# A change to a kernel

A Trainium2 kernel in raw Bass. Each change is traced through the code before it is run; then its result is given, and at the end why.

## The inputs

From the reference program:

~~~python
kernel_name = 'mk_xattn_seq_d2_seqx_r8_fb2a8a'
~~~

The reference program's inputs, by name, type and shape:

~~~text
x: float32 [128, 64, 128]
ctx_1024: float32 [128, 64, 128]
mask_BxS2_ik0: int32 [128, 64]
L0_xattn_Wq: float32 [128, 128]
L0_xattn_bq: float32 [128]
L0_xattn_Wk: float32 [128, 128]
L0_xattn_bk: float32 [128]
L0_xattn_Wv: float32 [128, 128]
L0_xattn_bv: float32 [128]
L0_xattn_gamma: float32 [128]
L0_xattn_beta: float32 [128]
L1_xattn_sa_wq: float32 [128, 128]
L1_xattn_sa_bq: float32 [128]
L1_xattn_sa_wk: float32 [128, 128]
L1_xattn_sa_bk: float32 [128]
L1_xattn_sa_wv: float32 [128, 128]
L1_xattn_sa_bv: float32 [128]
L1_xattn_sa_wo: float32 [128, 128]
L1_xattn_sa_bo: float32 [128]
L1_xattn_ca_wq: float32 [128, 128]
L1_xattn_ca_bq: float32 [128]
L1_xattn_ca_wk: float32 [128, 128]
L1_xattn_ca_bk: float32 [128]
L1_xattn_ca_wv: float32 [128, 128]
L1_xattn_ca_bv: float32 [128]
L1_xattn_ca_wo: float32 [128, 128]
L1_xattn_ca_bo: float32 [128]
L1_xattn_ff_w1: float32 [128, 512]
L1_xattn_ff_b1: float32 [512]
L1_xattn_ff_w2: float32 [512, 128]
L1_xattn_ff_b2: float32 [128]
L1_xattn_ln1_g: float32 [128]
L1_xattn_ln1_b: float32 [128]
L1_xattn_ln2_g: float32 [128]
L1_xattn_ln2_b: float32 [128]
L1_xattn_ln3_g: float32 [128]
L1_xattn_ln3_b: float32 [128]
~~~

## The kernel

This version passes the check below. Parts that the changes do not touch are left out, as marked.

~~~python
from contextlib import ExitStack
import numpy as np
import concourse.bass as bass
from concourse import mybir
F32 = mybir.dt.float32
ALU = mybir.AluOpType
ACT = mybir.ActivationFunctionType
AX = mybir.AxisListType
B, S, D, H, FF = 128, 64, 128, 16, 512
DH = D // H
P = 128
TILES = B * S // P
LAYERS = 3
G = LAYERS * TILES
HALF = H // 2
PAIRS = HALF // 2
VC = 2 * DH
EPS = 1e-5
SCALE = float(1.0 / np.sqrt(np.float32(DH)))
SLOTS = 4
FCH = FF // P
GROUP = 4
GROUPS = TILES // GROUP
SELF, CROSS = 1, 2
# ... lines 25 to 31 left out
    def value(self, k=0):
        return self.n + k if self.r is None else self.r * self.stride + (self.n + k)
    def rounds(self, k=0):
        n = (self.n - k) // self.stride
        return 16 * n if self.r is None else self.r * 16 + 16 * n
    @property
    def layer(self):
        return self.n // TILES
# ... lines 40 to 45 left out
def due(count):
    return not isinstance(count, int) or count >= 1
def walk_tiles(eng, step, before, after):
    for n in range(-before, 2 * SLOTS):
        step(At(n, SLOTS))
    for layer in range(LAYERS):
        first, last = layer * TILES + 2 * SLOTS, (layer + 1) * TILES - 2 * SLOTS
        with eng.Fori(0, (last - first) // SLOTS) as r:
            for k in range(SLOTS):
                step(At(first + k, SLOTS, r))
        end = G + after if layer == LAYERS - 1 else (layer + 1) * TILES + 2 * SLOTS
        for n in range(last, end):
            step(At(n, SLOTS))
def walk_groups(eng, step, before, after):
    for n in range(-before, 4):
        step(At(n, 2))
    with eng.Fori(0, (GROUPS - 8) // 2) as r:
        for k in range(2):
            step(At(4 + k, 2, r))
    for n in range(GROUPS - 4, GROUPS + after):
        step(At(n, 2))
def exists(g):
    return 0 <= g.n < G
def group_exists(j):
    return 0 <= j.n < GROUPS
def build(nc, a, out, mid):
    ctx = ExitStack()
    with ctx:
        def sb(name, shape, dt=F32):
            return ctx.enter_context(nc.sbuf_tensor(name, shape, dt))
        def bank(name):
            return ctx.enter_context(nc.psum_tensor(name, [P, 512], F32))
        def sem(name):
            return ctx.enter_context(nc.semaphore(name))
        ident = sb("ident", [P, P])
        head_mask = sb("head_mask", [P, H])
        neg_half = sb("neg_half", [P, GROUP])
        w_q = sb("w_q", [P, LAYERS, D])
        w_k = sb("w_k", [P, LAYERS, D])
        w_v = sb("w_v", [P, LAYERS, D])
        w_o = sb("w_o", [P, LAYERS, D])
        b_q = sb("b_q", [P, LAYERS])
        b_k = sb("b_k", [P, LAYERS])
        b_v = sb("b_v", [P, LAYERS, H // 2, DH])
        b_o = sb("b_o", [P, LAYERS, D])
        ln_g = sb("ln_g", [P, LAYERS + 1, D])
        ln_b = sb("ln_b", [P, LAYERS + 1, D])
        w_1 = sb("w_1", [P, FF])
        b_1 = sb("b_1", [P, FCH])
        w_2 = sb("w_2", [P, FCH, D])
        b_2 = sb("b_2", [P, D])
        mask_i = sb("mask_i", [P, TILES], mybir.dt.int32)
# ... lines 98 to 101 left out
        x_res = sb("x_res", [P, SLOTS, D])
        xcT = sb("xcT", [P, SLOTS, 2, P])
        QT = sb("QT", [P, SLOTS, P])
        KT = sb("KT", [P, SLOTS, P])
        Kx = sb("Kx", [P, 2, 2, H, S])
        v_sum = sb("v_sum", [P, 2, H // 2, DH])
        Vx = sb("Vx", [P, SLOTS, 2, H // 2, 2, VC])
        row_max = sb("row_max", [P, 2, H])
        shifted = sb("shifted", [P, 2, 2, HALF, S])
        probs = sb("probs", [P, 2, 2, HALF * S])
        PT = sb("PT", [P, 2, 2, PAIRS, P])
        OT = sb("OT", [P, 2, 2, P])
        inv_sum = sb("inv_sum", [P, 2, H])
        attn = sb("attn", [P, 2, H, DH])
        attnT = sb("attnT", [P, 2, P])
        y_x = sb("y_x", [P, D])
        z = sb("z", [P, SLOTS, D])
        stats = sb("stats", [P, 6])
        mean_var = sb("mean_var", [P, SLOTS, 2])
# ... lines 121 to 138 left out
        proj_bank = bank("proj_bank")
        score_bank = [bank("score_bank0"), bank("score_bank1")]
        pt_bank = [bank("pt_bank0"), bank("pt_bank1")]
        ot_bank = bank("ot_bank")
        tail_bank = bank("tail_bank")
        loaded = sem("loaded")
        consts_zero = sem("consts_zero")
        consts_band = sem("consts_band")
        consts_set = sem("consts_set")
        mask_cast = sem("mask_cast")
        mask_set = sem("mask_set")
        v_zeroed = sem("v_zeroed")
        v_ones = sem("v_ones")
        x_loaded = [sem(f"x_loaded{s}") for s in range(SLOTS)]
        c_loaded = [sem(f"c_loaded{s}") for s in range(SLOTS)]
        res_loaded = [sem(f"res_loaded{s}") for s in range(SLOTS)]
# ... lines 155 to 157 left out
        projected = sem("projected")
        k_ready = sem("k_ready")
        q_ready = sem("q_ready")
        v_added = sem("v_added")
        v_ready = sem("v_ready")
        k_spread = sem("k_spread")
        scored = [sem("scored0"), sem("scored1")]
# ... lines 165 to 169 left out
        pv_done = sem("pv_done")
# ... lines 171 to 175 left out
        attn_copied = sem("attn_copied")
        y_done = sem("y_done")
        tail_free = sem("tail_free")
        z_ready = sem("z_ready")
        stats_ready = sem("stats_ready")
        mean_ready = sem("mean_ready")
        var_ready = sem("var_ready")
# ... lines 183 to 212 left out
        def column(v, n):
            return v.rearrange("(c p) -> p c", p=n)
        def row(v):
            return v.rearrange("(a n) -> a n", a=1).to_broadcast([P, v.shape[0]])
        L1 = "L1_xattn_"
        kinds = ["L0_xattn_W", L1 + "sa_w", L1 + "ca_w"]
        biases = ["L0_xattn_b", L1 + "sa_b", L1 + "ca_b"]
        loads = []
        for n in range(LAYERS):
            loads += [(w_q[:, n, :], a[kinds[n] + "q"]), (w_k[:, n, :], a[kinds[n] + "k"]),
                      (w_v[:, n, :], a[kinds[n] + "v"]),
                      (b_q[:, n:n + 1], column(a[biases[n] + "q"], P)),
                      (b_k[:, n:n + 1], column(a[biases[n] + "k"], P))]
            for e in range(2):
                of_heads = a[biases[n] + "v"].rearrange("(c e d) -> e c d", e=2, d=DH)[e:e + 1, :, :]
                loads.append((b_v[e * S:(e + 1) * S, n, :, :], of_heads.to_broadcast([S, H // 2, DH])))
            if n:
                loads += [(w_o[:, n, :], a[kinds[n] + "o"]), (b_o[:, n, :], row(a[biases[n] + "o"]))]
        for n, (g, b) in enumerate([("L0_xattn_gamma", "L0_xattn_beta")] +
                                   [(L1 + f"ln{i}_g", L1 + f"ln{i}_b") for i in (1, 2, 3)]):
            loads += [(ln_g[:, n, :], row(a[g])), (ln_b[:, n, :], row(a[b]))]
        loads += [(w_1[:, :], a[L1 + "ff_w1"]), (b_1[:, :], column(a[L1 + "ff_b1"], P)),
                  (w_2[:, :, :], a[L1 + "ff_w2"].rearrange("(c p) n -> p c n", p=P)),
                  (b_2[:, :], row(a[L1 + "ff_b2"])),
                  (mask_i[:, :], a["mask_BxS2_ik0"].rearrange("(t b) s -> (b s) t", b=P // S))]
        LOADED = 16 * len(loads)
        @block.sync
        def _(sp):
            def weights_loaded(g):
                if g.r is not None:
                    sp.wait_ge(loaded, LOADED)
            def load_inputs(g):
                weights_loaded(g)
                if due(g.value(1 - SLOTS)):
                    sp.wait_ge(in_transposed, g.value(1 - SLOTS))
                src, tile = x_t if g.layer == 0 else mid_t[g.layer - 1], g.value(-g.layer * TILES)
                sp.dma_start(x_in[:, g.slot, :], tile_of(src, tile)).then_inc(x_loaded[g.slot], 16)
                if g.layer != SELF:
                    sp.dma_start(c_in[:, g.slot, :], tile_of(c_t, tile)).then_inc(c_loaded[g.slot], 16)
            def load_residual(g):
                weights_loaded(g)
                if due(g.value(1 - SLOTS)):
                    sp.wait_ge(z_ready, g.value(1 - SLOTS))
                src, tile = x_t if g.layer == 0 else mid_t[g.layer - 1], g.value(-g.layer * TILES)
                sp.dma_start(x_res[:, g.slot, :], tile_of(src, tile)).then_inc(res_loaded[g.slot], 16)
# ... lines 258 to 262 left out
            def step(i):
                if exists(i + 6):
                    load_inputs(i + 6)
                if exists(i):
                    load_residual(i)
                if exists(i - 3):
                    store(i - 3)
            with nc.allow_non_contiguous_dma(reason="biases and the mask, once"):
                for dst, src in loads:
                    sp.dma_start(dst, src).then_inc(loaded, 16)
            walk_tiles(sp, step, 6, 3)
            def load_group(j):
                weights_loaded(j)
                if due(j.value(-1)):
                    sp.wait_ge(f_z_ready, j.value(-1))
                sp.dma_start(f_in[:, j.par, :, :], group_of(mid_t[2], j.value())).then_inc(f_loaded[j.par], 16)
            def store_group(j):
# ... lines 280 to 293 left out
        def _(pe):
            def transpose_inputs(g):
                pe.wait_ge(x_loaded[g.slot], g.rounds(-SLOTS))
                if g.layer != SELF:
                    pe.wait_ge(c_loaded[g.slot], g.rounds(-SLOTS + (TILES if g.layer == CROSS else 0)))
                if due(g.value()):
                    pe.wait_ge(in_copied, g.value())
                last = nc.tensor.transpose(in_bank[:, 0:P], x_in[:, g.slot, :], ident[:, :])
                if g.layer != SELF:
                    last = nc.tensor.transpose(in_bank[:, P:2 * P], c_in[:, g.slot, :], ident[:, :])
                last.then_inc(in_transposed, 1)
            def project(g):
                kv = 0 if g.layer == SELF else 1
                pe.wait_ge(in_copied, g.value(1))
                if due(g.value()):
                    pe.wait_ge(v_ready, g.value())
                q_src, kv_src = xcT[:, g.slot, 0, :], xcT[:, g.slot, kv, :]
                nc.tensor.matmul(proj_bank[:, P:2 * P], w_k[:, g.layer, :], kv_src, start=True, stop=True)
                nc.tensor.matmul(proj_bank[:, 0:P], w_q[:, g.layer, :], q_src, start=True, stop=True)
                for b in range(2):
                    for e in range(2):
                        heads = w_v[:, g.layer, :].rearrange("p (c e d) -> p e c d", e=2, d=DH)[:, e, :, :]
                        last = nc.tensor.matmul(proj_bank[e * S:(e + 1) * S, 2 * P + b * S:2 * P + (b + 1) * S],
                                                kv_src[:, b * S:(b + 1) * S], heads, start=True, stop=True)
                last.then_inc(projected, 1)
            def score(g, h):
                pe.wait_ge(q_ready, g.value(1))
                pe.wait_ge(k_spread, g.value(1))
                if due(g.value()):
                    pe.wait_ge(shift_ready[h], g.value())
                for b in range(2):
                    last = nc.tensor.matmul(score_bank[h][b * S:(b + 1) * S, :],
                                            QT[:, g.slot, b * S:(b + 1) * S],
                                            Kx[:, g.par, b, h * HALF:(h + 1) * HALF, :],
                                            start=True, stop=True)
                last.then_inc(scored[h], 1)
            def transpose_probs(g, h):
                pe.wait_ge(exp_ready[h], g.value(1))
                if due(g.value()):
                    pe.wait_ge(pt_copied[h], g.value())
                for c in range(PAIRS):
                    last = nc.tensor.transpose(pt_bank[h][:, c * P:(c + 1) * P],
                                               probs[:, g.par, h, c * P:(c + 1) * P], ident[:, :])
                last.then_inc(probs_transposed[h], 1)
            def weigh_values(g, h):
                pe.wait_ge(pt_copied[h], g.value(1))
                if h == 0:
                    pe.wait_ge(v_ready, g.value(1))
                    if due(g.value()):
                        pe.wait_ge(ot_copied, g.value())
                for b in range(2):
                    for c in range(PAIRS):
                        last = nc.tensor.matmul(
                            ot_bank[32 * c:32 * c + 32, h * P + b * S:h * P + (b + 1) * S],
                            Vx[:, g.slot, b, h * PAIRS + c, :, :],
                            PT[:, g.par, h, c, b * S:(b + 1) * S], start=True, stop=True)
                if h == 1:
                    last.then_inc(pv_done, 1)
            def transpose_back(g):
                pe.wait_ge(ot_copied, g.value(1))
                if due(g.value()):
                    pe.wait_ge(tail_free, g.value())
                for h in range(2):
                    last = nc.tensor.transpose(tail_bank[:, h * P:(h + 1) * P], OT[:, g.par, h, :],
                                               ident[:, :])
                last.then_inc(o_back, 1)
            def transpose_attn(g):
                pe.wait_ge(attn_ready, g.value(1 - TILES))
                nc.tensor.transpose(tail_bank[:, 2 * P:3 * P], attn[:, g.par, :, :], ident[:, :])\
                    .then_inc(attn_transposed, 1)
            def project_out(g):
                pe.wait_ge(attn_copied, g.value(1 - TILES))
                nc.tensor.matmul(tail_bank[:, 3 * P:4 * P], attnT[:, g.par, :], w_o[:, g.layer, :],
                                 start=True, stop=True).then_inc(y_done, 1)
            def step(i):
                if exists(i):
                    transpose_probs(i, 0)
                if exists(i - 1):
                    transpose_back(i - 1)
                if exists(i):
                    transpose_probs(i, 1)
                if exists(i + 1):
                    score(i + 1, 0)
                if exists(i + 3):
                    project(i + 3)
                if exists(i - 1) and (i - 1).layer:
                    transpose_attn(i - 1)
                if exists(i):
                    weigh_values(i, 0)
                if exists(i + 1):
                    score(i + 1, 1)
                if exists(i - 1) and (i - 1).layer:
                    project_out(i - 1)
                if exists(i):
                    weigh_values(i, 1)
                if exists(i + 4):
                    transpose_inputs(i + 4)
            pe.wait_ge(consts_set, 2)
            pe.wait_ge(loaded, LOADED)
            walk_tiles(pe, step, 4, 1)
            hid_bank = score_bank + pt_bank
# ... lines 395 to 421 left out
            def group_step(j):
# ... lines 423 to 426 left out
                if group_exists(j):
                    down(j)
            pe.wait_ge(norm_ready, G)
            walk_groups(pe, group_step, 1, 0)
        @block.scalar
        def _(act):
            def copy_inputs(g):
                n = 1 if g.layer == SELF else 2
                act.wait_ge(in_transposed, g.value(1))
                if due(g.value(1 - SLOTS)):
                    act.wait_ge(projected, g.value(1 - SLOTS))
                nc.scalar.activation(xcT[:, g.slot, 0:n, :].rearrange("p n t -> p (n t)"),
                                     in_bank[:, 0:n * P], ACT.Copy).then_inc(in_copied, 1)
            def exponentials(g, h):
                if g.layer == 0:
                    act.wait_ge(mask_set, 1)
                act.wait_ge(shift_ready[h], g.value(1))
                if due(g.value(-1)):
                    act.wait_ge(probs_transposed[h], g.value(-1))
                if g.layer:
                    scale = SCALE
                elif g.r is None:
                    scale = row_scale[:, g.n:g.n + 1]
                else:
                    scale = row_scale[:, bass.ds(g.value(), 1)]
                nc.scalar.activation(probs[:, g.par, h, :],
                                     shifted[:, g.par, h, :, :].rearrange("p h k -> p (h k)"),
                                     ACT.Exp, scale=scale).then_inc(exp_ready[h], 1)
            def copy_pt(g, h):
                act.wait_ge(probs_transposed[h], g.value(1))
                if due(g.value(-1)):
                    act.wait_ge(pv_done, g.value(-1))
                nc.scalar.activation(PT[:, g.par, h, :, :].rearrange("p c q -> p (c q)"),
                                     pt_bank[h][:, :], ACT.Copy).then_inc(pt_copied[h], 1)
            def copy_ot(g):
                act.wait_ge(pv_done, g.value(1))
                if due(g.value(-1)):
                    act.wait_ge(o_back, g.value(-1))
                nc.scalar.activation(OT[:, g.par, :, :].rearrange("p h q -> p (h q)"),
                                     ot_bank[:, 0:2 * P], ACT.Copy).then_inc(ot_copied, 1)
# ... lines 467 to 472 left out
            def step(i):
                if exists(i):
                    copy_pt(i, 0)
                    copy_pt(i, 1)
                if exists(i - 1) and (i - 1).layer:
                    copy_attn(i - 1)
                if exists(i + 1):
                    exponentials(i + 1, 0)
                if exists(i + 4):
                    copy_inputs(i + 4)
                if exists(i):
                    copy_ot(i)
                if exists(i + 1):
                    exponentials(i + 1, 1)
            walk_tiles(act, step, 4, 1)
            hid_bank = score_bank + pt_bank
            def group_step(j):
# ... lines 490 to 502 left out
            walk_groups(act, group_step, 1, 0)
        @block.vector
        def _(dve):
            def take_projections(g):
                dve.wait_ge(projected, g.value(1))
                if due(g.value(1 - SLOTS)):
                    dve.wait_ge(k_spread, g.value(1 - SLOTS))
                first = g.layer == 0
                nc.vector.tensor_scalar(KT[:, g.slot, :], proj_bank[:, P:2 * P],
                                        b_k[:, g.layer:g.layer + 1], 0.0 if first else None,
                                        ALU.add, ALU.max if first else ALU.bypass).then_inc(k_ready, 1)
                if due(g.value(1 - SLOTS)):
                    dve.wait_ge(scored[1], g.value(1 - SLOTS))
                nc.vector.tensor_scalar(QT[:, g.slot, :], proj_bank[:, 0:P],
                                        b_q[:, g.layer:g.layer + 1], 0.0 if first else None,
                                        ALU.add, ALU.max if first else ALU.bypass).then_inc(q_ready, 1)
                if due(g.value(1 - SLOTS)):
                    dve.wait_ge(pv_done, g.value(1 - SLOTS))
                v_psum = proj_bank[:, 2 * P:3 * P].rearrange("p (b c d) -> p b c d", b=2, d=DH)
                if first:
                    bias = b_v[:, 0, :, :].unsqueeze(1).to_broadcast([P, 2, H // 2, DH])
                    if due(g.value()):
                        dve.wait_ge(v_ready, g.value())
                    nc.vector.tensor_tensor(v_sum[:, :, :, :], v_psum, bias, ALU.add).then_inc(v_added, 1)
                    dve.wait_ge(v_added, g.value(1))
                for e in range(2):
                    rows = slice(e * S, (e + 1) * S)
                    dst = Vx[rows, g.slot, :, :, e, 0:DH]
                    if first:
                        last = nc.vector.tensor_scalar(dst, v_sum[rows, :, :, :], 0.0, None, ALU.max)
                    else:
                        bias = b_v[rows, g.layer, :, :].unsqueeze(1).to_broadcast([S, 2, H // 2, DH])
                        last = nc.vector.tensor_tensor(dst, v_psum[rows, :, :, :], bias, ALU.add)
                last.then_inc(v_ready, 1)
            def maxima(g, h):
                dve.wait_ge(scored[h], g.value(1))
                nc.vector.tensor_reduce(row_max[:, g.par, h * HALF:(h + 1) * HALF],
                                        score_bank[h][:, :].rearrange("p (h k) -> p h k", k=S),
                                        AX.X, ALU.max).then_inc(max_ready[h], 1)
            def shift(g, h):
                dve.wait_ge(max_ready[h], g.value(1))
                if due(g.value(-1)):
                    dve.wait_ge(exp_ready[h], g.value(-1))
                top = row_max[:, g.par, h * HALF:(h + 1) * HALF].unsqueeze(2).to_broadcast([P, HALF, S])
                nc.vector.tensor_tensor(shifted[:, g.par, h, :, :],
                                        score_bank[h][:, :].rearrange("p (h k) -> p h k", k=S),
                                        top, ALU.subtract).then_inc(shift_ready[h], 1)
# ... lines 550 to 554 left out
            def normalise(g):
                dve.wait_ge(inv_ready, g.value(1))
                inv = inv_sum[:, g.par, :].unsqueeze(2).to_broadcast([P, H, DH])
                if g.layer:
                    if due(g.value(-1 - TILES)):
                        dve.wait_ge(attn_transposed, g.value(-1 - TILES))
                nc.vector.tensor_tensor(attn[:, g.par, :, :], tail_view()[:, :, 0:DH], inv, ALU.mult)\
                    .then_inc(attn_ready if g.layer else tail_free, 1)
            def residual(g):
                dve.wait_ge(res_loaded[g.slot], g.rounds(-SLOTS))
                if due(g.value(1 - SLOTS)):
                    dve.wait_ge(norm_ready, g.value(1 - SLOTS))
                if g.layer == 0:
                    dve.wait_ge(tail_free, g.value(1))
                    nc.vector.tensor_tensor(z[:, g.slot, :], attn[:, g.par, :, :].rearrange("p h d -> p (h d)"),
                                            x_res[:, g.slot, :], ALU.add).then_inc(z_ready, 1)
                else:
                    dve.wait_ge(y_done, g.value(1 - TILES))
                    nc.vector.tensor_tensor(y_x[:, :], tail_bank[:, 3 * P:4 * P], x_res[:, g.slot, :],
                                            ALU.add).then_inc(tail_free, 1)
                    dve.wait_ge(tail_free, g.value(1))
                    nc.vector.tensor_tensor(z[:, g.slot, :], y_x[:, :], b_o[:, g.layer, :],
                                            ALU.add).then_inc(z_ready, 1)
            def moments(g):
                dve.wait_ge(z_ready, g.value(1))
                nc.vector.bn_stats(stats[:, :], z[:, g.slot, :]).then_inc(stats_ready, 1)
                dve.wait_ge(v_ones, 2)
                dve.wait_ge(stats_ready, g.value(1))
                nc.vector.bn_aggr(mean_var[:, g.slot, :], stats[:, :]).then_inc(mean_ready, 1)
                dve.wait_ge(mean_ready, g.value(1))
                nc.vector.tensor_scalar(var_eps[:, g.slot:g.slot + 1], mean_var[:, g.slot, 1:2], EPS, None,
                                        ALU.add).then_inc(var_ready, 1)
# ... lines 587 to 591 left out
                                        rstd[:, g.slot:g.slot + 1], ALU.subtract, ALU.mult)\
                    .then_inc(norm_ready, 1)
            def step(i):
                if exists(i - 1):
                    invert(i - 1)
                if exists(i - 2):
                    layer_norm(i - 2)
                if exists(i - 1):
                    normalise(i - 1)
                if exists(i + 1):
                    maxima(i + 1, 0)
                if exists(i + 3):
                    take_projections(i + 3)
                if exists(i + 1):
                    shift(i + 1, 0)
                if exists(i + 1):
                    maxima(i + 1, 1)
                if exists(i - 1):
                    residual(i - 1)
                if exists(i + 1):
                    shift(i + 1, 1)
                if exists(i - 1):
                    moments(i - 1)
            nc.vector.memset(Vx[:, :, :, :, :, :].rearrange("p s b c e v -> p (s b c e v)"), 0.0)\
                .then_inc(v_zeroed, 1)
            dve.wait_ge(v_zeroed, 1)
            for e in range(2):
                nc.vector.memset(Vx[e * S:(e + 1) * S, :, :, :, e, DH:DH + 1]
                                 .rearrange("p s b c v -> p (s b c v)"), 1.0).then_inc(v_ones, 1)
            dve.wait_ge(loaded, LOADED)
            nc.vector.tensor_copy(mask_f[:, :], mask_i[:, :]).then_inc(mask_cast, 1)
            dve.wait_ge(mask_cast, 1)
            nc.vector.tensor_scalar(row_scale[:, :], mask_f[:, :], 0.0, SCALE, ALU.not_equal, ALU.mult)\
# ... lines 625 to 676 left out
        def _(pool):
            def spread_keys(g):
                pool.wait_ge(k_ready, g.value(1))
                if due(g.value(-1)):
                    pool.wait_ge(scored[1], g.value(-1))
                for b in range(2):
                    keys = KT[:, g.slot, b * S:(b + 1) * S].unsqueeze(1).to_broadcast([P, H, S])
                    only = head_mask[:, :].unsqueeze(2).to_broadcast([P, H, S])
                    last = nc.gpsimd.tensor_tensor(Kx[:, g.par, b, :, :], keys, only, ALU.mult)
                last.then_inc(k_spread, 1)
            def root(g):
                pool.wait_ge(var_ready, g.value(1))
                if due(g.value(1 - SLOTS)):
                    pool.wait_ge(norm_ready, g.value(1 - SLOTS))
                nc.gpsimd.tensor_tensor(rstd[:, g.slot:g.slot + 1], var_eps[:, g.slot:g.slot + 1],
                                        neg_half[:, 0:1], ALU.pow).then_inc(rstd_ready, 1)
            def scale(g):
                pool.wait_ge(norm_ready, g.value(1))
                if due(g.value()):
                    pool.wait_ge(out_ready, g.value())
                nc.gpsimd.tensor_tensor(scaled[:, :], normed[:, g.slot, :], ln_g[:, g.layer, :], ALU.mult)\
                    .then_inc(gamma_done, 1)
                if due(g.rounds()):
                    pool.wait_ge(stored[g.slot], g.rounds())
                pool.wait_ge(gamma_done, g.value(1))
                nc.gpsimd.tensor_tensor(x_out[:, g.slot, :], scaled[:, :], ln_b[:, g.layer, :], ALU.add)\
                    .then_inc(out_ready, 1)
            def step(i):
                if exists(i + 2):
                    spread_keys(i + 2)
                if exists(i - 2):
                    scale(i - 2)
                if exists(i - 1):
                    root(i - 1)
            nc.gpsimd.memset(ident[:, :], 0.0).then_inc(consts_zero, 1)
            nc.gpsimd.memset(head_mask[:, :], 1.0).then_inc(consts_zero, 1)
            nc.gpsimd.memset(neg_half[:, :], -0.5).then_inc(consts_zero, 1)
            pool.wait_ge(consts_zero, 3)
            nc.gpsimd.affine_select(out=ident[:, :], in_=ident[:, :], compare_op=ALU.not_equal, fill=1.0,
                                    base=0, pattern=[[-1, P]], channel_multiplier=1).then_inc(consts_set, 1)
            nc.gpsimd.affine_select(out=head_mask[:, :], in_=head_mask[:, :], compare_op=ALU.is_ge, fill=0.0,
                                    base=0, pattern=[[-DH, H]], channel_multiplier=1).then_inc(consts_band, 1)
            pool.wait_ge(consts_band, 1)
            nc.gpsimd.affine_select(out=head_mask[:, :], in_=head_mask[:, :], compare_op=ALU.is_ge, fill=0.0,
                                    base=DH - 1, pattern=[[DH, H]], channel_multiplier=-1)\
                .then_inc(consts_set, 1)
            pool.wait_ge(consts_set, 2)
            pool.wait_ge(loaded, LOADED)
            walk_tiles(pool, step, 3, 2)
            def group_root(j):
                pool.wait_ge(f_var_ready, j.value(1))
                if due(j.value(-1)):
                    pool.wait_ge(f_norm_ready, j.value(-1))
                nc.gpsimd.tensor_tensor(f_rstd[:, j.par, :], f_ve[:, j.par, :], neg_half[:, :], ALU.pow)\
                    .then_inc(f_rstd_ready, 1)
# ... lines 732 to 750 left out
def kernel(**inputs):
# ... lines 752 to 755 left out
    for name, value in inputs.items():
# ... lines 757 to 760 left out
        args[name] = nc.dram_tensor(name, v.shape, mybir.dt.from_np(v.dtype), kind="ExternalInput").ap()
    out = nc.dram_tensor("out", (B * S, D), F32, kind="ExternalOutput").ap()
    mid = [nc.dram_tensor(f"layer{n}_out", (B * S, D), F32, kind="Internal").ap() for n in range(LAYERS)]
# ... lines 764 to 767 left out
~~~

## The check

Each version is built for the chip and then run in the instruction-level simulator with its race detector on. The run must end, and the outputs must be finite and agree with the reference within bounds. A version can fail by a data race, a semaphore race, a deadlock, NaN or inf, wrong values, a read of memory that it has not written, or a refusal by the build. The simulator fills memory that was never written with NaN and refuses most reads of bytes that still belong to an earlier tile. The race detector takes semaphore waits and drains, with what follows from them, as order. Queue order serves between TensorE's matmuls and transposes, except in the row-tile case below; on another engine it does not order a compute instruction's write after an earlier compute instruction's read, whatever the distance. It also counts as data races, when nothing orders them, two engines on one PSUM bank and 32-partition quadrant, reads included; two matmuls from different row tiles of one tiling mode into one bank and quadrant; and two Pool instructions in which different Q7 cores both read or both write the same 16 partitions, the cores being counted from each operand's start partition. A wait on an engine's compute instruction covers its earlier compute instructions. Most reads of SBUF or PSUM bytes last written under another tensor's name are refused, padding included.

## Change 1, to the kernel above

~~~diff
--- before.py
+++ after.py
@@ -78,7 +78,8 @@
         def sem(name):
             return ctx.enter_context(nc.semaphore(name))
         ident = sb("ident", [P, P])
-        head_mask = sb("head_mask", [P, H])
+        head_mask = sb("head_mask", [P, 2, HALF])
+        own_head = sb("own_head", [P, HALF])
         neg_half = sb("neg_half", [P, GROUP])
         w_q = sb("w_q", [P, LAYERS, D])
         w_k = sb("w_k", [P, LAYERS, D])
@@ -86,7 +87,8 @@
         w_o = sb("w_o", [P, LAYERS, D])
         b_q = sb("b_q", [P, LAYERS])
         b_k = sb("b_k", [P, LAYERS])
-        b_v = sb("b_v", [P, LAYERS, H // 2, DH])
+        b_v = sb("b_v", [1, LAYERS, D])
+        ones_row = sb("ones_row", [1, S])
         b_o = sb("b_o", [P, LAYERS, D])
         ln_g = sb("ln_g", [P, LAYERS + 1, D])
         ln_b = sb("ln_b", [P, LAYERS + 1, D])
@@ -103,8 +105,7 @@
         xcT = sb("xcT", [P, SLOTS, 2, P])
         QT = sb("QT", [P, SLOTS, P])
         KT = sb("KT", [P, SLOTS, P])
-        Kx = sb("Kx", [P, 2, 2, H, S])
-        v_sum = sb("v_sum", [P, 2, H // 2, DH])
+        Kx = sb("Kx", [P, 2, 2, HALF, S])
         Vx = sb("Vx", [P, SLOTS, 2, H // 2, 2, VC])
         row_max = sb("row_max", [P, 2, H])
         shifted = sb("shifted", [P, 2, 2, HALF, S])
@@ -114,7 +115,7 @@
         inv_sum = sb("inv_sum", [P, 2, H])
         attn = sb("attn", [P, 2, H, DH])
         attnT = sb("attnT", [P, 2, P])
-        y_x = sb("y_x", [P, D])
+        x_bias = sb("x_bias", [P, SLOTS, D])
         z = sb("z", [P, SLOTS, D])
         stats = sb("stats", [P, 6])
         mean_var = sb("mean_var", [P, SLOTS, 2])
@@ -142,6 +143,8 @@
         ot_bank = bank("ot_bank")
         tail_bank = bank("tail_bank")
         loaded = sem("loaded")
+        loaded_late = sem("loaded_late")
+        mask_loaded = sem("mask_loaded")
         consts_zero = sem("consts_zero")
         consts_band = sem("consts_band")
         consts_set = sem("consts_set")
@@ -158,7 +161,6 @@
         projected = sem("projected")
         k_ready = sem("k_ready")
         q_ready = sem("q_ready")
-        v_added = sem("v_added")
         v_ready = sem("v_ready")
         k_spread = sem("k_spread")
         scored = [sem("scored0"), sem("scored1")]
@@ -176,6 +178,7 @@
         attn_copied = sem("attn_copied")
         y_done = sem("y_done")
         tail_free = sem("tail_free")
+        res_biased = sem("res_biased")
         z_ready = sem("z_ready")
         stats_ready = sem("stats_ready")
         mean_ready = sem("mean_ready")
@@ -217,25 +220,23 @@
         L1 = "L1_xattn_"
         kinds = ["L0_xattn_W", L1 + "sa_w", L1 + "ca_w"]
         biases = ["L0_xattn_b", L1 + "sa_b", L1 + "ca_b"]
-        loads = []
+        first_layer, late = [], [(mask_i[:, :], a["mask_BxS2_ik0"].rearrange("(t b) s -> (b s) t", b=P // S))]
         for n in range(LAYERS):
-            loads += [(w_q[:, n, :], a[kinds[n] + "q"]), (w_k[:, n, :], a[kinds[n] + "k"]),
+            loads = late if n else first_layer
+            loads += [(w_k[:, n, :], a[kinds[n] + "k"]), (w_q[:, n, :], a[kinds[n] + "q"]),
                       (w_v[:, n, :], a[kinds[n] + "v"]),
+                      (b_k[:, n:n + 1], column(a[biases[n] + "k"], P)),
                       (b_q[:, n:n + 1], column(a[biases[n] + "q"], P)),
-                      (b_k[:, n:n + 1], column(a[biases[n] + "k"], P))]
-            for e in range(2):
-                of_heads = a[biases[n] + "v"].rearrange("(c e d) -> e c d", e=2, d=DH)[e:e + 1, :, :]
-                loads.append((b_v[e * S:(e + 1) * S, n, :, :], of_heads.to_broadcast([S, H // 2, DH])))
+                      (b_v[:, n, :], a[biases[n] + "v"].rearrange("(a n) -> a n", a=1))]
             if n:
                 loads += [(w_o[:, n, :], a[kinds[n] + "o"]), (b_o[:, n, :], row(a[biases[n] + "o"]))]
         for n, (g, b) in enumerate([("L0_xattn_gamma", "L0_xattn_beta")] +
                                    [(L1 + f"ln{i}_g", L1 + f"ln{i}_b") for i in (1, 2, 3)]):
-            loads += [(ln_g[:, n, :], row(a[g])), (ln_b[:, n, :], row(a[b]))]
-        loads += [(w_1[:, :], a[L1 + "ff_w1"]), (b_1[:, :], column(a[L1 + "ff_b1"], P)),
-                  (w_2[:, :, :], a[L1 + "ff_w2"].rearrange("(c p) n -> p c n", p=P)),
-                  (b_2[:, :], row(a[L1 + "ff_b2"])),
-                  (mask_i[:, :], a["mask_BxS2_ik0"].rearrange("(t b) s -> (b s) t", b=P // S))]
-        LOADED = 16 * len(loads)
+            late += [(ln_g[:, n, :], row(a[g])), (ln_b[:, n, :], row(a[b]))]
+        late += [(w_1[:, :], a[L1 + "ff_w1"]), (b_1[:, :], column(a[L1 + "ff_b1"], P)),
+                 (w_2[:, :, :], a[L1 + "ff_w2"].rearrange("(c p) n -> p c n", p=P)),
+                 (b_2[:, :], row(a[L1 + "ff_b2"]))]
+        LOADED, LOADED_LATE = 16 * len(first_layer), 16 * len(late)
         @block.sync
         def _(sp):
             def weights_loaded(g):
@@ -263,14 +264,15 @@
             def step(i):
                 if exists(i + 6):
                     load_inputs(i + 6)
-                if exists(i):
-                    load_residual(i)
+                if exists(i + 1):
+                    load_residual(i + 1)
                 if exists(i - 3):
                     store(i - 3)
             with nc.allow_non_contiguous_dma(reason="biases and the mask, once"):
-                for dst, src in loads:
+                load_inputs(At(0, SLOTS))
+                for dst, src in first_layer:
                     sp.dma_start(dst, src).then_inc(loaded, 16)
-            walk_tiles(sp, step, 6, 3)
+            walk_tiles(sp, step, 5, 3)
             def load_group(j):
                 weights_loaded(j)
                 if due(j.value(-1)):
@@ -303,6 +305,8 @@
                     last = nc.tensor.transpose(in_bank[:, P:2 * P], c_in[:, g.slot, :], ident[:, :])
                 last.then_inc(in_transposed, 1)
             def project(g):
+                if g.n == TILES:
+                    pe.wait_ge(loaded_late, LOADED_LATE)
                 kv = 0 if g.layer == SELF else 1
                 pe.wait_ge(in_copied, g.value(1))
                 if due(g.value()):
@@ -310,21 +314,28 @@
                 q_src, kv_src = xcT[:, g.slot, 0, :], xcT[:, g.slot, kv, :]
                 nc.tensor.matmul(proj_bank[:, P:2 * P], w_k[:, g.layer, :], kv_src, start=True, stop=True)
                 nc.tensor.matmul(proj_bank[:, 0:P], w_q[:, g.layer, :], q_src, start=True, stop=True)
+                for e in range(2):
+                    bias = b_v[:, g.layer, :].rearrange("p (c e d) -> p e c d", e=2, d=DH)[:, e, :, :]
+                    nc.tensor.matmul(proj_bank[e * S:(e + 1) * S, 2 * P:3 * P], ones_row[:, :],
+                                     bias.unsqueeze(1).to_broadcast([1, 2, H // 2, DH]),
+                                     start=True, stop=False, skip_group_check=True)
                 for b in range(2):
                     for e in range(2):
                         heads = w_v[:, g.layer, :].rearrange("p (c e d) -> p e c d", e=2, d=DH)[:, e, :, :]
                         last = nc.tensor.matmul(proj_bank[e * S:(e + 1) * S, 2 * P + b * S:2 * P + (b + 1) * S],
-                                                kv_src[:, b * S:(b + 1) * S], heads, start=True, stop=True)
+                                                kv_src[:, b * S:(b + 1) * S], heads, start=False,
+                                                stop=True, skip_group_check=True)
                 last.then_inc(projected, 1)
             def score(g, h):
                 pe.wait_ge(q_ready, g.value(1))
                 pe.wait_ge(k_spread, g.value(1))
                 if due(g.value()):
                     pe.wait_ge(shift_ready[h], g.value())
+                rows = slice(h * HALF * DH, (h + 1) * HALF * DH)
                 for b in range(2):
                     last = nc.tensor.matmul(score_bank[h][b * S:(b + 1) * S, :],
-                                            QT[:, g.slot, b * S:(b + 1) * S],
-                                            Kx[:, g.par, b, h * HALF:(h + 1) * HALF, :],
+                                            QT[rows, g.slot, b * S:(b + 1) * S],
+                                            Kx[rows, g.par, b, :, :],
                                             start=True, stop=True)
                 last.then_inc(scored[h], 1)
             def transpose_probs(g, h):
@@ -351,8 +362,10 @@
                     last.then_inc(pv_done, 1)
             def transpose_back(g):
                 pe.wait_ge(ot_copied, g.value(1))
-                if due(g.value()):
+                if (g - 1).layer == 0 and due(g.value()):
                     pe.wait_ge(tail_free, g.value())
+                elif due(g.value()):
+                    pe.wait_ge(z_ready, g.value())
                 for h in range(2):
                     last = nc.tensor.transpose(tail_bank[:, h * P:(h + 1) * P], OT[:, g.par, h, :],
                                                ident[:, :])
@@ -362,30 +375,32 @@
                 nc.tensor.transpose(tail_bank[:, 2 * P:3 * P], attn[:, g.par, :, :], ident[:, :])\
                     .then_inc(attn_transposed, 1)
             def project_out(g):
+                if g.n == TILES:
+                    pe.wait_ge(loaded_late, LOADED_LATE)
                 pe.wait_ge(attn_copied, g.value(1 - TILES))
                 nc.tensor.matmul(tail_bank[:, 3 * P:4 * P], attnT[:, g.par, :], w_o[:, g.layer, :],
                                  start=True, stop=True).then_inc(y_done, 1)
             def step(i):
-                if exists(i):
-                    transpose_probs(i, 0)
+                if exists(i + 1):
+                    score(i + 1, 0)
                 if exists(i - 1):
                     transpose_back(i - 1)
                 if exists(i):
+                    transpose_probs(i, 0)
+                if exists(i + 1):
+                    score(i + 1, 1)
+                if exists(i):
                     transpose_probs(i, 1)
-                if exists(i + 1):
-                    score(i + 1, 0)
                 if exists(i + 3):
                     project(i + 3)
                 if exists(i - 1) and (i - 1).layer:
                     transpose_attn(i - 1)
                 if exists(i):
                     weigh_values(i, 0)
-                if exists(i + 1):
-                    score(i + 1, 1)
+                if exists(i):
+                    weigh_values(i, 1)
                 if exists(i - 1) and (i - 1).layer:
                     project_out(i - 1)
-                if exists(i):
-                    weigh_values(i, 1)
                 if exists(i + 4):
                     transpose_inputs(i + 4)
             pe.wait_ge(consts_set, 2)
@@ -427,6 +442,7 @@
                 if group_exists(j):
                     down(j)
             pe.wait_ge(norm_ready, G)
+            pe.wait_ge(loaded_late, LOADED_LATE)
             walk_groups(pe, group_step, 1, 0)
         @block.scalar
         def _(act):
@@ -452,6 +468,27 @@
                 nc.scalar.activation(probs[:, g.par, h, :],
                                      shifted[:, g.par, h, :, :].rearrange("p h k -> p (h k)"),
                                      ACT.Exp, scale=scale).then_inc(exp_ready[h], 1)
+            def take_projections(g):
+                if g.n == TILES:
+                    act.wait_ge(loaded_late, LOADED_LATE)
+                func = ACT.Relu if g.layer == 0 else ACT.Identity
+                act.wait_ge(projected, g.value(1))
+                if due(g.value(1 - SLOTS)):
+                    act.wait_ge(k_spread, g.value(1 - SLOTS))
+                nc.scalar.activation(KT[:, g.slot, :], proj_bank[:, P:2 * P], func,
+                                     bias=b_k[:, g.layer:g.layer + 1]).then_inc(k_ready, 1)
+                if due(g.value(1 - SLOTS)):
+                    act.wait_ge(scored[1], g.value(1 - SLOTS))
+                nc.scalar.activation(QT[:, g.slot, :], proj_bank[:, 0:P], func,
+                                     bias=b_q[:, g.layer:g.layer + 1]).then_inc(q_ready, 1)
+                if due(g.value(1 - SLOTS)):
+                    act.wait_ge(pv_done, g.value(1 - SLOTS))
+                for e in range(2):
+                    rows = slice(e * S, (e + 1) * S)
+                    last = nc.scalar.activation(
+                        Vx[rows, g.slot, :, :, e, 0:DH],
+                        proj_bank[rows, 2 * P:3 * P].rearrange("p (b c d) -> p b c d", b=2, d=DH), func)
+                last.then_inc(v_ready, 1)
             def copy_pt(g, h):
                 act.wait_ge(probs_transposed[h], g.value(1))
                 if due(g.value(-1)):
@@ -473,17 +510,24 @@
             def step(i):
                 if exists(i):
                     copy_pt(i, 0)
+                if exists(i + 1):
+                    exponentials(i + 1, 0)
+                if exists(i):
                     copy_pt(i, 1)
                 if exists(i - 1) and (i - 1).layer:
                     copy_attn(i - 1)
-                if exists(i + 1):
-                    exponentials(i + 1, 0)
+                if exists(i + 3):
+                    take_projections(i + 3)
+                if exists(i + 1):
+                    exponentials(i + 1, 1)
+                if exists(i):
+                    copy_ot(i)
                 if exists(i + 4):
                     copy_inputs(i + 4)
-                if exists(i):
-                    copy_ot(i)
-                if exists(i + 1):
-                    exponentials(i + 1, 1)
+            with nc.allow_non_contiguous_dma(reason="biases and the mask, once"):
+                for dst, src in late:
+                    act.dma_start(dst, src).then_inc(loaded_late, 16)
+            act.wait_ge(loaded, LOADED)
             walk_tiles(act, step, 4, 1)
             hid_bank = score_bank + pt_bank
             def group_step(j):
@@ -503,37 +547,6 @@
             walk_groups(act, group_step, 1, 0)
         @block.vector
         def _(dve):
-            def take_projections(g):
-                dve.wait_ge(projected, g.value(1))
-                if due(g.value(1 - SLOTS)):
-                    dve.wait_ge(k_spread, g.value(1 - SLOTS))
-                first = g.layer == 0
-                nc.vector.tensor_scalar(KT[:, g.slot, :], proj_bank[:, P:2 * P],
-                                        b_k[:, g.layer:g.layer + 1], 0.0 if first else None,
-                                        ALU.add, ALU.max if first else ALU.bypass).then_inc(k_ready, 1)
-                if due(g.value(1 - SLOTS)):
-                    dve.wait_ge(scored[1], g.value(1 - SLOTS))
-                nc.vector.tensor_scalar(QT[:, g.slot, :], proj_bank[:, 0:P],
-                                        b_q[:, g.layer:g.layer + 1], 0.0 if first else None,
-                                        ALU.add, ALU.max if first else ALU.bypass).then_inc(q_ready, 1)
-                if due(g.value(1 - SLOTS)):
-                    dve.wait_ge(pv_done, g.value(1 - SLOTS))
-                v_psum = proj_bank[:, 2 * P:3 * P].rearrange("p (b c d) -> p b c d", b=2, d=DH)
-                if first:
-                    bias = b_v[:, 0, :, :].unsqueeze(1).to_broadcast([P, 2, H // 2, DH])
-                    if due(g.value()):
-                        dve.wait_ge(v_ready, g.value())
-                    nc.vector.tensor_tensor(v_sum[:, :, :, :], v_psum, bias, ALU.add).then_inc(v_added, 1)
-                    dve.wait_ge(v_added, g.value(1))
-                for e in range(2):
-                    rows = slice(e * S, (e + 1) * S)
-                    dst = Vx[rows, g.slot, :, :, e, 0:DH]
-                    if first:
-                        last = nc.vector.tensor_scalar(dst, v_sum[rows, :, :, :], 0.0, None, ALU.max)
-                    else:
-                        bias = b_v[rows, g.layer, :, :].unsqueeze(1).to_broadcast([S, 2, H // 2, DH])
-                        last = nc.vector.tensor_tensor(dst, v_psum[rows, :, :, :], bias, ALU.add)
-                last.then_inc(v_ready, 1)
             def maxima(g, h):
                 dve.wait_ge(scored[h], g.value(1))
                 nc.vector.tensor_reduce(row_max[:, g.par, h * HALF:(h + 1) * HALF],
@@ -561,19 +574,17 @@
                 nc.vector.tensor_tensor(attn[:, g.par, :, :], tail_view()[:, :, 0:DH], inv, ALU.mult)\
                     .then_inc(attn_ready if g.layer else tail_free, 1)
             def residual(g):
-                dve.wait_ge(res_loaded[g.slot], g.rounds(-SLOTS))
                 if due(g.value(1 - SLOTS)):
                     dve.wait_ge(norm_ready, g.value(1 - SLOTS))
                 if g.layer == 0:
+                    dve.wait_ge(res_loaded[g.slot], g.rounds(-SLOTS))
                     dve.wait_ge(tail_free, g.value(1))
                     nc.vector.tensor_tensor(z[:, g.slot, :], attn[:, g.par, :, :].rearrange("p h d -> p (h d)"),
                                             x_res[:, g.slot, :], ALU.add).then_inc(z_ready, 1)
                 else:
                     dve.wait_ge(y_done, g.value(1 - TILES))
-                    nc.vector.tensor_tensor(y_x[:, :], tail_bank[:, 3 * P:4 * P], x_res[:, g.slot, :],
-                                            ALU.add).then_inc(tail_free, 1)
-                    dve.wait_ge(tail_free, g.value(1))
-                    nc.vector.tensor_tensor(z[:, g.slot, :], y_x[:, :], b_o[:, g.layer, :],
+                    dve.wait_ge(res_biased, g.value(1 - TILES))
+                    nc.vector.tensor_tensor(z[:, g.slot, :], tail_bank[:, 3 * P:4 * P], x_bias[:, g.slot, :],
                                             ALU.add).then_inc(z_ready, 1)
             def moments(g):
                 dve.wait_ge(z_ready, g.value(1))
@@ -592,24 +603,22 @@
                                         rstd[:, g.slot:g.slot + 1], ALU.subtract, ALU.mult)\
                     .then_inc(norm_ready, 1)
             def step(i):
+                if exists(i + 1):
+                    maxima(i + 1, 0)
                 if exists(i - 1):
                     invert(i - 1)
+                if exists(i + 1):
+                    shift(i + 1, 0)
+                if exists(i - 1):
+                    normalise(i - 1)
                 if exists(i - 2):
                     layer_norm(i - 2)
-                if exists(i - 1):
-                    normalise(i - 1)
-                if exists(i + 1):
-                    maxima(i + 1, 0)
-                if exists(i + 3):
-                    take_projections(i + 3)
-                if exists(i + 1):
-                    shift(i + 1, 0)
                 if exists(i + 1):
                     maxima(i + 1, 1)
+                if exists(i + 1):
+                    shift(i + 1, 1)
                 if exists(i - 1):
                     residual(i - 1)
-                if exists(i + 1):
-                    shift(i + 1, 1)
                 if exists(i - 1):
                     moments(i - 1)
             nc.vector.memset(Vx[:, :, :, :, :, :].rearrange("p s b c e v -> p (s b c e v)"), 0.0)\
@@ -618,7 +627,7 @@
             for e in range(2):
                 nc.vector.memset(Vx[e * S:(e + 1) * S, :, :, :, e, DH:DH + 1]
                                  .rearrange("p s b c v -> p (s b c v)"), 1.0).then_inc(v_ones, 1)
-            dve.wait_ge(loaded, LOADED)
+            dve.wait_ge(loaded_late, LOADED_LATE)
             nc.vector.tensor_copy(mask_f[:, :], mask_i[:, :]).then_inc(mask_cast, 1)
             dve.wait_ge(mask_cast, 1)
             nc.vector.tensor_scalar(row_scale[:, :], mask_f[:, :], 0.0, SCALE, ALU.not_equal, ALU.mult)\
@@ -680,9 +689,9 @@
                 if due(g.value(-1)):
                     pool.wait_ge(scored[1], g.value(-1))
                 for b in range(2):
-                    keys = KT[:, g.slot, b * S:(b + 1) * S].unsqueeze(1).to_broadcast([P, H, S])
-                    only = head_mask[:, :].unsqueeze(2).to_broadcast([P, H, S])
-                    last = nc.gpsimd.tensor_tensor(Kx[:, g.par, b, :, :], keys, only, ALU.mult)
+                    keys = KT[:, g.slot, b * S:(b + 1) * S].unsqueeze(1).to_broadcast([P, HALF, S])
+                    own = own_head[:, :].unsqueeze(2).to_broadcast([P, HALF, S])
+                    last = nc.gpsimd.tensor_tensor(Kx[:, g.par, b, :, :], keys, own, ALU.mult)
                 last.then_inc(k_spread, 1)
             def root(g):
                 pool.wait_ge(var_ready, g.value(1))
@@ -690,6 +699,11 @@
                     pool.wait_ge(norm_ready, g.value(1 - SLOTS))
                 nc.gpsimd.tensor_tensor(rstd[:, g.slot:g.slot + 1], var_eps[:, g.slot:g.slot + 1],
                                         neg_half[:, 0:1], ALU.pow).then_inc(rstd_ready, 1)
+            def bias_residual(g):
+                pool.wait_ge(res_loaded[g.slot], g.rounds(-SLOTS))
+                pool.wait_ge(z_ready, g.value(1 - SLOTS))
+                nc.gpsimd.tensor_tensor(x_bias[:, g.slot, :], x_res[:, g.slot, :], b_o[:, g.layer, :], ALU.add)\
+                    .then_inc(res_biased, 1)
             def scale(g):
                 pool.wait_ge(norm_ready, g.value(1))
                 if due(g.value()):
@@ -702,27 +716,35 @@
                 nc.gpsimd.tensor_tensor(x_out[:, g.slot, :], scaled[:, :], ln_b[:, g.layer, :], ALU.add)\
                     .then_inc(out_ready, 1)
             def step(i):
+                if exists(i - 2):
+                    root(i - 2)
                 if exists(i + 2):
                     spread_keys(i + 2)
-                if exists(i - 2):
-                    scale(i - 2)
-                if exists(i - 1):
-                    root(i - 1)
+                if exists(i) and (i).layer:
+                    bias_residual(i)
+                if exists(i - 3):
+                    scale(i - 3)
             nc.gpsimd.memset(ident[:, :], 0.0).then_inc(consts_zero, 1)
-            nc.gpsimd.memset(head_mask[:, :], 1.0).then_inc(consts_zero, 1)
+            nc.gpsimd.memset(head_mask[:, :, :], 1.0).then_inc(consts_zero, 1)
             nc.gpsimd.memset(neg_half[:, :], -0.5).then_inc(consts_zero, 1)
-            pool.wait_ge(consts_zero, 3)
+            nc.gpsimd.memset(ones_row[:, :], 1.0).then_inc(consts_zero, 1)
+            pool.wait_ge(consts_zero, 4)
             nc.gpsimd.affine_select(out=ident[:, :], in_=ident[:, :], compare_op=ALU.not_equal, fill=1.0,
                                     base=0, pattern=[[-1, P]], channel_multiplier=1).then_inc(consts_set, 1)
-            nc.gpsimd.affine_select(out=head_mask[:, :], in_=head_mask[:, :], compare_op=ALU.is_ge, fill=0.0,
-                                    base=0, pattern=[[-DH, H]], channel_multiplier=1).then_inc(consts_band, 1)
+            nc.gpsimd.affine_select(out=head_mask[:, :, :], in_=head_mask[:, :, :], compare_op=ALU.is_ge,
+                                    fill=0.0, base=0, pattern=[[-DH * HALF, 2], [-DH, HALF]],
+                                    channel_multiplier=1).then_inc(consts_band, 1)
             pool.wait_ge(consts_band, 1)
-            nc.gpsimd.affine_select(out=head_mask[:, :], in_=head_mask[:, :], compare_op=ALU.is_ge, fill=0.0,
-                                    base=DH - 1, pattern=[[DH, H]], channel_multiplier=-1)\
+            nc.gpsimd.affine_select(out=head_mask[:, :, :], in_=head_mask[:, :, :], compare_op=ALU.is_ge,
+                                    fill=0.0, base=DH - 1, pattern=[[DH * HALF, 2], [DH, HALF]],
+                                    channel_multiplier=-1).then_inc(consts_band, 1)
+            pool.wait_ge(consts_band, 2)
+            nc.gpsimd.tensor_tensor(own_head[:, :], head_mask[:, 0, :], head_mask[:, 1, :], ALU.add)\
                 .then_inc(consts_set, 1)
             pool.wait_ge(consts_set, 2)
             pool.wait_ge(loaded, LOADED)
-            walk_tiles(pool, step, 3, 2)
+            pool.wait_ge(loaded_late, LOADED_LATE)
+            walk_tiles(pool, step, 3, 3)
             def group_root(j):
                 pool.wait_ge(f_var_ready, j.value(1))
                 if due(j.value(-1)):
~~~

### Trace

1. Hunks in order.
 - Buffers: `head_mask` becomes `[P, 2, HALF]`; `own_head`, `ones_row` and `x_bias` are new; `b_v` shrinks to `[1, LAYERS, D]`; `Kx` is halved; `v_sum` and `y_x` go.
 - Semaphores: `loaded_late`, `mask_loaded` and `res_biased` are new; `v_added` goes.
 - Loads: split into `first_layer` (sync, `loaded`) and `late` (scalar queue, `loaded_late`).
 - Sync: the residual load runs one tile earlier; tile 0's input is loaded first.
 - PE: V bias as a K=1 matmul in `proj_bank`; scores on 64 rows; `transpose_back` waits on `z_ready` after layer 0; step order changes.
 - Scalar: gains `take_projections`; step order changes.
 - Vector: loses it; `residual` reads `x_bias`; step order changes.
 - Pool: half-width `spread_keys`, new `bias_residual`, new mask set-up, walk to +3.

2. Masks. Is `own_head` right? The selects keep 1 where p − 64a − 8b ≥ 0 and 7 − p + 64a + 8b ≥ 0, so partition p belongs to head 8a + b. The sum over a gives one where (p // 8) mod 8 = b. Each stage is held by `consts_band` 1, then 2. `consts_set` reaches 2 only after `consts_zero` 4, so PE's `pe.wait_ge(consts_set, 2)` also covers `ones_row`.

3. Scores. For h=1, rows 64..127 of `QT` meet rows 64..127 of `Kx`, where local head b is head 8 + b: the old columns of `score_bank[1]`. Can two row tiles hit one bank? h=0 always uses row tile 0 with `score_bank0`, and h=1 uses row tile 64 with `score_bank1`. The banks differ, so they cannot. `Kx` reuse waits `scored[1]` ≥ g−1, meaning tile g−2 of the same parity is finished, and both halves precede that increment.

4. V bias. The `start=True` matmul on partitions e·64..e·64+63 clears the bits of two quadrants over the whole bank and writes columns 256..383. The K and Q columns keep their data, since the Trainium skill's PSUM page says only bits are cleared. The four `start=False` matmuls then add to columns 256..319 and 320..383. The bias order (b, c, d) equals the weight order (c, d) per b. The K=1 operands start at partition 0, like the K=128 ones, so no second row tile of one mode is involved. The values hold.

5. Loads. `b_k`, `b_q` and `b_v` of layer 0 are in `first_layer`; scalar now has `act.wait_ge(loaded, LOADED)`. At g = 64 both PE and scalar wait `loaded_late`, and Pool and Vector wait it at the start. No late load depends on compute, so no cycle starts there.

6. Residual. `bias_residual(64)` waits `res_loaded` and `z_ready` ≥ 61, so tile 60 has left slot 0 of `x_bias`. `residual` waits `res_biased` ≥ g − 63, one for g = 64. The next load of the `x_res` slot waits `z_ready` ≥ g − 3, whose instruction itself waited on `res_biased`; the Pool read is therefore ordered.

7. `tail_bank`. For g = 64, (g−1).layer is 0 and PE waits `tail_free` ≥ 64, exactly the 64 increments of layer 0. For g = 65 it waits `z_ready` ≥ 65, which covers the read of columns 384..511 for tile 64. At g = 0, (g−1).layer is −1 and `due(0)` is false, so nothing is waited. That closes.

8. Deadlock in a middle trip. PE step i starts with `score(i+1, 0)`, needing `k_spread` i+2 from Pool step i−1, which needs `k_ready` from scalar step i−2. Scalar's `exponentials(i+1, 0)` needs Vector's first shift of step i, fed by that first score. `project(i+3)` needs `v_ready` i+3 from scalar step i−1. `transpose_back(i-1)` needs `z_ready` i−1, from Vector step i−1, after `project_out(i-2)` in PE step i−1. No cycle appears in the printed lines; `copy_attn`, `invert` and `layer_norm` are partly left out.

9. The moved block and its neighbours. On Vector, `take_projections` ran after this engine's own `memset(Vx...)`, followed by `dve.wait_ge(v_zeroed, 1)` and the ones memsets with `v_ones`. The write `Vx[rows, g.slot, :, :, e, 0:DH]` now comes from scalar. Which wait orders it after the zeroing memset, which covers every slot and those same columns?

10. Tracing scalar's start. It issues the late DMAs and waits `loaded`. Step −4 runs `copy_inputs(0)`, waiting `in_transposed` 1. Step −3 runs `take_projections(0)`, waiting `projected` 1; with g = 0, the `k_spread`, `scored[1]` and `pv_done` waits are not due, since value(−3) = −3. Neither `v_zeroed` nor `v_ones` is named there.

11. Does the order follow indirectly? `projected` comes from PE `project(0)`, which waited `in_copied` 1 (scalar); `v_ready` is not due. PE earlier waited `consts_set` (Pool), `loaded` (sync DMAs) and `x_loaded`/`c_loaded`. The Pool set-up waits only its own constants. The load of tile 0 waits on nothing from Vector. So no increment by Vector reaches this chain.

12. The first Vector increment scalar consumes is `mask_set`, in `exponentials(0, 0)` at step −1. By then `take_projections(0)` at step −3 and `take_projections(1)` at step −2 have written slots 0 and 1. Only tile 2, after that wait in step −1, is ordered behind the memset. The architecture page of the Trainium skill says engines run in parallel unless a semaphore stands between them. The two writes to slots 0 and 1 are therefore an unordered pair on every schedule.

13. Do values break too? The memset is 2048 fp32 per partition, a short instruction at the very start, while tile 0 waits for DMAs, a transpose and projections. The zeros most likely land first, so the numbers probably survive. PE's read of `Vx` is covered, since `weigh_values(0, 0)` follows probabilities that needed `shift_ready` from Vector after all three memsets. That protects the reader, but not the two writers.

14. Remaining places. `activation` reading PSUM and writing SBUF on 64 partitions from 0 or 64 is legal for ScalarE, and Pool touches SBUF only. `mask_loaded` is unused. No read of unwritten bytes was found: `x_bias` is written before use, and the ones columns of `Vx` still come from Vector.

15. Weighing: the one fault found is the write-after-write on `Vx` between Vector's zeroing memset and scalar's first two `take_projections`. It depends on no timing, because the detector needs a semaphore path and none exists. The forecast is a data race.

Verdict before the run: it fails with a data race (chance of passing: 4 in 100).

### Result

The version failed with a data race.

~~~text
RaceCondition: Single-core race (core 0)
WRITE(Vx) without proper synchronization with prior op WRITE(Vx) which is DVE instruction #1, but this WRITE is only synchronized with DVE instructions through #0.
Prior Instruction I-7070 : DVE Memset out=[dt.float32@Vx_set:[[2048, 128], [1, 2048]]] mode=Const constant=0  update:S[v_zeroed]++1
Current Instruction I-5150 : ACT Activation out=[dt.float32@Vx_set:[[2048, 64], [32, 16], [1, 8]]] in=[dt.float32@proj_bank_set+256:[[512, 64], [1, 128]], 0, 1, 0] func=ActivationFunctionType.Relu 
~~~

## Trying a fix

Steps 9 to 12 found this. The prior DVE Memset that updates `v_zeroed` and the Relu reading `proj_bank` from column 256 are the unordered writers of `Vx`. Moving `take_projections` to scalar lost Vector's order; scalar must wait for Vector's set-up before its first tile.

~~~diff
--- before.py
+++ after.py
@@ -529,4 +529,5 @@
                     act.dma_start(dst, src).then_inc(loaded_late, 16)
             act.wait_ge(loaded, LOADED)
+            act.wait_ge(v_ones, 2)
             walk_tiles(act, step, 4, 1)
             hid_bank = score_bank + pt_bank
~~~

`v_ones` reaches 2 only after both ones memsets, and those follow the zeroing memset on Vector, so every scalar write of `Vx` comes after all three. Vector issues them before its first external wait, so no cycle can form, and no later increment raises `v_ones`. The risk left is a fault hidden behind this one, in the reordered steps or in left-out lines. The printed waits on the banks and on `x_bias` were recounted and hold. Chance of passing: 84 in 100.

The patched version passed the check.

The run confirms that ordering ScalarE behind Vector's set-up removes the race and that the check meets no second fault; it does not show the patched version on a chip. The patch cures the fault and keeps the whole change. It orders more than the fault needs: `copy_inputs(0)` and the first projections also wait for the ones memsets. A wait for `v_zeroed` at 1, in `take_projections` for tile 0, would be a narrower place, not run.

## Why change 1 failed

The check gives the rule: two engines that write the same bytes need a chain of waits between the writes. Before the change both writers of `Vx` were on Vector, where `dve.wait_ge(v_zeroed, 1)` stood ahead of every projection.

The architecture page of the Trainium skill calls unsynchronised access to one memory a real hazard, so a chip is exposed too: a late memset would erase V of tile 0 or 1.

The trace in hindsight. Steps 9 to 12 decided it.

Step 12 is too narrow in one sentence: "Only tile 2, after that wait in step −1, is ordered". Tile 2 and every later tile are ordered behind `mask_set`. Tiles 0 and 1 are each unordered with the memset; they are not a pair with each other. Step 6 is wrong in one detail: tile 60 belongs to layer 0, whose `residual` never uses `x_bias`, so at g = 64 nothing has to leave slot 0, and that wait first guards a reuse at g = 68.

Step 13's "most likely land first" is a guess about timing, which no run on a chip tested. Step 8 rests partly on left-out lines, as it states; the patched version keeps the step order of the change on every engine and ended its run, which bears that step out.

To carry over. When a writer moves to another engine, look for one-time initialisation of its target on the old engine, and check that the first trips on the new engine, where slot-reuse waits are not yet due, are still ordered behind it, by a wait of their own or through a chain of waits.
